# Start-up reschedule of the Strassen-style gated FFN kernel: step 0's outputs moved to the down-projection PSUM banks, early waits and element-wise work reordered across engines

A Trainium2 kernel in raw Bass, reviewed for correctness before it was run.

## The reference

~~~python
import numpy as np
import jax
import jax.numpy as jnp
def _softmax(x, axis=-1):
    return jax.nn.softmax(x, axis=axis)
def _gelu(x):
    return jax.nn.gelu(x, approximate=True)
def _silu(x):
    return jax.nn.silu(x)
def _sigmoid(x):
    return jax.nn.sigmoid(x)
def _layernorm(x, axis=-1, eps=1e-05):
    m = jnp.mean(x, axis=axis, keepdims=True)
    v = jnp.var(x, axis=axis, keepdims=True)
    return (x - m) / jnp.sqrt(v + eps)
def _scatter_add(tgt, idx, src, axis=0):
    return tgt.at[idx].add(src)
def _segment_sum(src, seg, n):
    return jax.ops.segment_sum(src, seg, n)
kernel_name = 'mk_cond_resid_d1_seqx_r2_c23976'
def setup_inputs(seed: int=0):
    np.random.seed(seed)
    _w = jnp.asarray
    def _rec_inputs():
        import jax
        import jax.numpy as jnp
        _rk = jax.random.key(seed)
        x = -0.0003929 + 0.9999 * jax.random.normal(jax.random.fold_in(_rk, 1), (8, 512, 512), jnp.float32)
        _lenS = 512 - jax.random.randint(jax.random.fold_in(_rk, 7), (8,), 0, max(1, 512 // 4) + 1, jnp.int32)
        _lenS2 = 512 - jax.random.randint(jax.random.fold_in(_rk, 8), (8,), 0, max(1, 512 // 4) + 1, jnp.int32)
        itok_B_0_2 = jax.random.randint(jax.random.fold_in(_rk, 11), (8,), 0, 3, jnp.int32)
        return (x, itok_B_0_2)
    x, itok_B_0_2 = _rec_inputs()
    def _L0_cond_setup():
        import jax, jax.numpy as jnp
        import numpy as np
        D_MODEL = 512
        D_FF = 2048
        N_EXPERTS = 5
        BATCH = 8
        SEQ = 1024
        def _gated_ffn(x, wi0, wi1, wo):
            g = jax.nn.gelu(x @ wi0, approximate=True)
            l = x @ wi1
            return g * l @ wo
        key = jax.random.key(seed)
        ks = jax.random.split(key, 12)
        s = 0.02
        inp = {'hidden_states': jax.random.normal(ks[0], (BATCH, SEQ, D_MODEL), jnp.float32), 'type_label': jax.random.randint(ks[1], (BATCH,), 0, N_EXPERTS, jnp.int32), 'Wi0': jax.random.normal(ks[2], (N_EXPERTS, D_MODEL, D_FF), jnp.float32) * s, 'Wi1': jax.random.normal(ks[3], (N_EXPERTS, D_MODEL, D_FF), jnp.float32) * s, 'Wo': jax.random.normal(ks[4], (N_EXPERTS, D_FF, D_MODEL), jnp.float32) * s, 'sWi0': jax.random.normal(ks[5], (D_MODEL, D_FF), jnp.float32) * s, 'sWi1': jax.random.normal(ks[6], (D_MODEL, D_FF), jnp.float32) * s, 'sWo': jax.random.normal(ks[7], (D_FF, D_MODEL), jnp.float32) * s, 'g0': jax.random.normal(ks[8], (2 * D_MODEL, D_MODEL), jnp.float32) * s, 'g1': jax.random.normal(ks[9], (D_MODEL, 2), jnp.float32) * s}
        return inp
    _L0_cond_all = _L0_cond_setup()
    _L0_cond_in = {k: v for k, v in _L0_cond_all.items() if k in ('Wi0', 'Wi1', 'Wo', 'sWi0', 'sWi1', 'sWo', 'g0', 'g1')}
    del _L0_cond_all
    return {'x': x, 'itok_B_0_2': itok_B_0_2, 'L0_cond_Wi0': _L0_cond_in['Wi0'], 'L0_cond_Wi1': _L0_cond_in['Wi1'], 'L0_cond_Wo': _L0_cond_in['Wo'], 'L0_cond_sWi0': _L0_cond_in['sWi0'], 'L0_cond_sWi1': _L0_cond_in['sWi1'], 'L0_cond_sWo': _L0_cond_in['sWo'], 'L0_cond_g0': _L0_cond_in['g0'], 'L0_cond_g1': _L0_cond_in['g1']}
def reference(x, itok_B_0_2, L0_cond_Wi0, L0_cond_Wi1, L0_cond_Wo, L0_cond_sWi0, L0_cond_sWi1, L0_cond_sWo, L0_cond_g0, L0_cond_g1):
    import jax
    import jax.numpy as jnp
    def _L0_cond_ref(hidden_states, type_label, Wi0, Wi1, Wo, sWi0, sWi1, sWo, g0, g1):
        import jax, jax.numpy as jnp
        import numpy as np
        D_MODEL = 512
        D_FF = 2048
        N_EXPERTS = 5
        BATCH = 8
        SEQ = 1024
        def _gated_ffn(x, wi0, wi1, wo):
            g = jax.nn.gelu(x @ wi0, approximate=True)
            l = x @ wi1
            return g * l @ wo
        share_out = _gated_ffn(hidden_states, sWi0, sWi1, sWo)
        wi0 = Wi0[type_label]
        wi1 = Wi1[type_label]
        wo = Wo[type_label]
        hg = jax.nn.gelu(jnp.einsum('bsd,bdf->bsf', hidden_states, wi0), approximate=True)
        hl = jnp.einsum('bsd,bdf->bsf', hidden_states, wi1)
        expert_out = jnp.einsum('bsf,bfd->bsd', hg * hl, wo)
        gate_in = jnp.concatenate([expert_out[:, 0], share_out[:, 0]], axis=-1)
        weights = jax.nn.softmax(jax.nn.relu(gate_in @ g0) @ g1, axis=-1)
        w0 = weights[:, 0][:, None, None]
        w1 = weights[:, 1][:, None, None]
        return expert_out * w0 + share_out * w1
    x = x + _L0_cond_ref(x, itok_B_0_2, L0_cond_Wi0, L0_cond_Wi1, L0_cond_Wo, L0_cond_sWi0, L0_cond_sWi1, L0_cond_sWo, L0_cond_g0, L0_cond_g1)
    return x
_drawn_inputs = setup_inputs
def setup_inputs(seed=0):
    import zlib
    import numpy as np
    out = dict(_drawn_inputs(seed))
    spreads = {}
    factors = {'L0_cond_g0': 8.0, 'L0_cond_g1': 8.0}
    for name, (base, spread) in spreads.items():
        noise = np.random.default_rng([zlib.crc32(name.encode()), seed]).standard_normal(out[name].shape)
        drawn = base * np.exp(spread * noise) if base else spread * noise
        out[name] = jnp.asarray(drawn.astype(out[name].dtype))
    for name, factor in factors.items():
        out[name] = (out[name] * factor).astype(out[name].dtype)
    return out
~~~

## The kernel before

This version passed the check below.

Parts that the change does not touch are left out, as marked.

~~~python
from contextlib import ExitStack
import concourse.bass as bass
from concourse import mybir
F32 = mybir.dt.float32
F32R = mybir.dt.float32r
I32 = mybir.dt.int32
ALU = mybir.AluOpType
ACT = mybir.ActivationFunctionType
AX = mybir.AxisListType
RADD = bass.bass_isa.ReduceOp.add
P = 128
HALF = 256
IDLE_MATMULS = 20
HI, LO = 0, 1
EXPERT, SHARED = 0, 1
GATE, LIN = 0, 1
P5, P1, P6, P2, P7, P3, P4 = range(7)
PRODUCTS = 7
GROUPS = [(0, 4), (4, 6), (6, 7)]
LAST_OF = (P2, P3, P4)
PASSES = [(LO, HI), (HI, LO), (HI, HI)]
STEPS = 8
PAIR_STEPS = 3 * STEPS
PAIR_TURNS = 4 * STEPS
# ... lines 25 to 55 left out
def build(nc, x_cols, x_rows, labels, experts, shared, g0_rows, g1_rows, out):
    BATCH, _, KC, TOK = x_cols.shape
    N_EXPERTS, CHUNKS, _, CHUNK_W = experts.shape
    D = KC * P
    MC = TOK // P
    WI = 2 * D
    NC = g0_rows.shape[1]
    PAIRS = BATCH // 2
    N_STEPS = PAIRS * PAIR_STEPS
    N_TURNS = PAIRS * PAIR_TURNS
    PAIR_ADDS = 2 * STEPS * MC
    assert CHUNK_W == WI + D and KC == 4 and MC == 4 and TOK == 2 * HALF and CHUNKS == 2 * STEPS and BATCH % 2 == 0
    with ExitStack() as ctx:
        def sb(name, shape, dt=F32):
            return ctx.enter_context(nc.sbuf_tensor(name, shape, dt))
        def sem(name):
            return ctx.enter_context(nc.semaphore(name))
# ... lines 73 to 104 left out
        LAST_ROWS = [(0, PRODUCTS - MC), (PRODUCTS - MC, MC)]
        last_hs = [t[:, 0:2, :, :, :].rearrange("p f a k t -> p f (a k t)") for t in a_op]
        e_out = x_src[:, 0:MC, :, :].rearrange("p m k t -> p m (k t)")
        def bank(name):
            return ctx.enter_context(nc.psum_tensor(name, [P, 512], F32))
        ps_pv = ctx.enter_context(nc.psum_tensor("ps_pv", [P, 2, 512], F32))
        ps_p5, ps_v = ps_pv[:, 0, :], ps_pv[:, 1, :]
        ps_c11 = bank("ps_c11")
        ps_c21 = bank("ps_c21")
        ps_out = [bank(f"ps_out{m}") for m in range(MC)]
        def halves(ps):
            return ps.rearrange("p (a t) -> p a t", a=2)
        w_loaded = [sem(f"w_loaded{s}") for s in range(2)]
        wo_loaded = sem("wo_loaded")
        first_a = {i: sem(f"first_a{i}") for i in (P1, P7, P2, P4)}
        first_b = {i: sem(f"first_b{i}") for i in (P1, P7, P2, P3)}
        x_loaded = sem("x_loaded")
        labels_loaded = sem("labels_loaded")
        gate_weights_loaded = sem("gate_weights_loaded")
# ... lines 124 to 169 left out
        A_PLACE = {(0, 0): P1, (0, 1): P2, (1, 0): P7, (1, 1): P4}
        B_PLACE = {(0, 0): P1, (0, 1): P7, (1, 0): P2, (1, 1): P3}
        @block.sync
        def _(sp):
# ... lines 174 to 223 left out
            def next_a(n):
                if n + 2 < N_STEPS:
# ... lines 226 to 230 left out
                    load_a(n + 2, 1, 0, done)
                    sp.wait_ge(a_ready, a_splits(n, 2))
                    load_a(n + 2, 1, 1, done)
            def next_wo(n):
# ... lines 235 to 237 left out
            def expert_pass(b, n0):
# ... lines 239 to 243 left out
                for c in range(STEPS):
# ... lines 245 to 257 left out
                    if c == 5:
                        if b == 0:
                            sp.wait_ge(x_ready, x_splits(0, 2))
                        else:
                            sp.wait_ge(mixed, b * 2)
# ... lines 263 to 277 left out
            for m in range(MC):
                sp.wait_ge(last_mixed, m + 1)
                sp.dma_start(out[BATCH - 1, :, m, :], s_out[:, 1, m, :]).then_inc(out_stored, 16)
            sp.wait_ge(out_stored, 16 * (BATCH - 1 + MC))
        @block.tensor
        def _(pe):
            def product(i, j, h, ps, start):
                for a in (GATE, LIN):
                    for k in range(2):
# ... lines 287 to 294 left out
                    for q, (ap, xp) in enumerate(PASSES):
                        mm = nc.tensor.matmul(ps, a_op[ap][:, i, a, k, :],
                                              x_op[xp][:, i, k, :, :].rearrange("p h t -> p (h t)"),
                                              start=(start and k == 0 and q == 0), stop=(k == 1 and q == 2),
                                              skip_group_check=True)
                return mm
            def down(m, s, start, stop, hidden):
                for f in range(2):
                    for q, (hp, wp) in enumerate(PASSES):
                        mm = nc.tensor.matmul(ps_out[m][:, :], hidden[hp][:, f, m * P:(m + 1) * P], wo[s][wp][:, f, :],
                                              start=(start and f == 0 and q == 0), stop=(stop and f == 1 and q == 2),
                                              skip_group_check=True)
                return mm
            hidden_of = [[t[:, h, :, :] for t in hs] for h in range(2)]
            def direct(i, j, ps, start, order):
                for q, (ap, xp, ready) in enumerate(order):
                    for done, count in ready:
                        pe.wait_ge(done, count)
                    for a in (GATE, LIN):
                        for k in range(2):
                            mm = nc.tensor.matmul(ps[:, a * HALF:(a + 1) * HALF], a_op[ap][:, i, a, k, :],
                                                  x_op[xp][:, j, k, 0, :],
                                                  start=(start and q == 0 and a == 0 and k == 0),
                                                  stop=(q == 2 and a == 1 and k == 1), skip_group_check=True)
                return mm
            def first_step():
                direct(P1, P1, ps_c11, True, [(HI, HI, [(a_hi_done, 1), (x_hi_done, 1)]), (HI, LO, [(x_ready, 1)]),
                                              (LO, HI, [(a_ready, 1)])])
                direct(P2, P2, ps_c11, False, [(HI, HI, [(a_hi_done, 2), (x_hi_done, 2)]), (HI, LO, [(x_ready, 2)]),
                                               (LO, HI, [(a_ready, 2)])]).then_inc(direct_done, 1)
                direct(P1, P7, ps_p5, True, [(HI, HI, [(x_hi_done, 3)]), (LO, HI, []), (HI, LO, [(x_ready, 3)])])
                direct(P2, P3, ps_p5, False, [(HI, HI, [(x_hi_done, 4)]), (LO, HI, []), (HI, LO, [(x_ready, 4)])]
                       ).then_inc(direct_done, 1)
                direct(P7, P1, ps_c21, True, [(HI, HI, [(a_hi_done, 3)]), (HI, LO, []), (LO, HI, [(a_ready, 3)])])
                direct(P4, P2, ps_c21, False, [(HI, HI, [(a_hi_done, 4)]), (HI, LO, []), (LO, HI, [(a_ready, 4)])]
                       ).then_inc(direct_done, 1)
                product(P7, P7, 0, ps_v, True)
                product(P4, P3, 0, ps_v, False).then_inc(direct_done, 1)
            def c11_taken(t):
                if is_gate(t):
                    pe.wait_ge(gelu_done, gelus(t) + 1)
                else:
                    pe.wait_ge(product_done, products(t) + 1)
            def expert_tile(m, b, n):
                c = n % STEPS
                if c == 0 and b % 2 == 1:
                    pe.wait_ge(added, (b // 2 + 1) * PAIR_ADDS - MC + (m + 1))
                elif c == 0 and b > 0:
                    pe.wait_ge(out_copied, (b - 1) * MC + (m + 1))
                down(m, n % 2, c == 0, c == STEPS - 1, hidden_of[0]).then_inc(down_done, 1)
            def shared_tile(m, h, b, n):
                row = n % STEPS * 2 + h
                if row == 0:
                    pe.wait_ge(out_copied, b * MC + (m + 1))
                else:
                    pe.wait_ge(added, b // 2 * PAIR_ADDS + row * MC - MC + (m + 1))
                down(m, n % 2, True, True, hidden_of[h]).then_inc(down_done, 1)
            def expert_step(n, c, b):
                t = first_turn(n)
                h = b % 2
                def operands(i):
                    if i in (P1, P7, P4):
                        pe.wait_ge(a_ready, 5 if n == 1 and i == P1 else a_splits(n, (P1, P7, P4).index(i)))
                    if n == 1 and i == P6:
                        pe.wait_ge(a_ready, a_splits(1, 0))
                    if n > 1 and c == 0 and i == P1:
                        pe.wait_ge(x_ready, x_splits(b, 2))
                    if n == 1 and i in (P5, P6, P7, P4):
                        pe.wait_ge(x_ready, {P5: 5, P6: 6, P7: 7, P4: 8}[i])
                operands(P1)
                c11_taken(t - 1)
                product(P1, P1, h, ps_c11, True).then_inc(p_done[P1], 1)
                operands(P5)
                if n == 1:
                    pe.wait_ge(product_done, 2)
                else:
                    pe.wait_ge(c12_done, t - 1)
                product(P5, P5, h, ps_p5, True).then_inc(p_done[P5], 1)
                operands(P6)
                pe.wait_ge(p1_copied, t)
                product(P6, P6, h, ps_v, False).then_inc(p_done[P6], 1)
                product(P2, P2, h, ps_c11, False).then_inc(p_done[P2], 1)
                operands(P7)
                pe.wait_ge(v_copied, t)
                product(P7, P7, h, ps_v, False).then_inc(p_done[P7], 1)
                product(P3, P3, h, ps_p5, False).then_inc(p_done[P3], 1)
                pe.wait_ge(hid_ready, n)
                pe.wait_ge(wo_ready, n)
                very_last = n == N_STEPS - 1
                if c == 0 and h == 1:
                    for hb in range(2):
                        for m in range(MC):
                            shared_tile(m, hb, b - 1, n - 1)
                else:
                    of = b - 1 if c == 0 else b
                    for m in range(2 if very_last else MC):
                        expert_tile(m, of, n - 1)
                operands(P4)
                pe.wait_ge(u_copied, t)
                product(P4, P4, h, ps_c21, False).then_inc(p_done[P4], 1)
                if very_last:
                    for m in range(2, MC):
                        expert_tile(m, b, n - 1)
            def shared_turn(n, c, b, a):
                t = first_turn(n) + a
                if a == GATE:
                    pe.wait_ge(a_ready, a_splits(n, 0))
                    if c == 0:
                        pe.wait_ge(x_ready, x_splits(b + 1, 2))
                c11_taken(t - 1)
                wide_product(P1, a, ps_c11[:, :], True).then_inc(p_done[P1], 1)
                pe.wait_ge(c12_done, t - 1)
                wide_product(P5, a, ps_p5, True).then_inc(p_done[P5], 1)
                pe.wait_ge(p1_copied, t)
                wide_product(P6, a, ps_v, False).then_inc(p_done[P6], 1)
                wide_product(P2, a, ps_c11[:, :], False).then_inc(p_done[P2], 1)
                if a == GATE:
                    pe.wait_ge(a_ready, a_splits(n, 1))
                pe.wait_ge(v_copied, t)
                wide_product(P7, a, ps_v, False).then_inc(p_done[P7], 1)
                wide_product(P3, a, ps_p5, False).then_inc(p_done[P3], 1)
                if a == (GATE if c > 0 else LIN):
                    pe.wait_ge(hid_ready, n)
# ... lines 418 to 423 left out
                if a == GATE:
                    pe.wait_ge(a_ready, a_splits(n, 2))
                pe.wait_ge(u_copied, t)
                wide_product(P4, a, ps_c21[:, :], False).then_inc(p_done[P4], 1)
            def expert_pass(b, n0):
                for c in range(1 if b == 0 else 0, STEPS):
                    expert_step(n0 + c, c, b)
            def shared_pass(b, n0):
                for c in range(STEPS):
                    shared_turn(n0 + c, c, b, GATE)
                    shared_turn(n0 + c, c, b, LIN)
            pe.wait_ge(idle_ready, 1)
            for i in range(IDLE_MATMULS):
                nc.tensor.matmul(ps_out[0][:, :], idle[:, 0:P], idle[:, :], start=True, stop=True)
            first_step()
            schedule(expert_pass, shared_pass)
            pe.wait_ge(wo_ready, N_STEPS)
            for m in range(MC):
                pe.wait_ge(hid_ready, N_STEPS if m == 0 else N_STEPS + 1)
                down(m, 1, False, True, last_hs).then_inc(last_down_done, 1)
        @block.scalar
        def _(sc):
            def a_hi(m, g):
                if m == 1:
                    sc.wait_ge(direct_done, 4)
                else:
                    sc.wait_ge(p_done[LAST_OF[g]], last_turn(m - 1))
                sc.wait_ge(sums_done, m * 3 - (1 if g == 0 else 0))
                i, j = GROUPS[g]
                nc.scalar.copy(a_op[HI][:, i:j, :, :, :], a_src[m % 2][:, i:j, :, :, :]).then_inc(a_hi_done, 1)
            def x_hi(b, g, t):
                if t > 0:
                    sc.wait_ge(p_done[P4], t)
                sc.wait_ge(x_sums_done, b * 4 + (3 if g == 0 else 4))
                i, j = GROUPS[g]
                nc.scalar.copy(x_op[HI][:, i:j, :, b % 2, :], x_src[:, i:j, :, :]).then_inc(x_hi_done, 1)
            def first_a_hi(i):
                sc.wait_ge(first_a[i], 16)
                nc.scalar.copy(a_op[HI][:, i, :, :, :], a_src[0][:, i, :, :, :]).then_inc(a_hi_done, 1)
            def second_a_hi(i):
                sc.wait_ge(direct_done, 2)
                sc.wait_ge(sums_done, i // 2 + 1)
                nc.scalar.copy(a_op[HI][:, i:i + 2, :, :, :], a_src[1][:, i:i + 2, :, :, :]).then_inc(a_hi_done, 1)
            def first_x_hi(i):
                if i in first_b:
                    sc.wait_ge(first_b[i], 16)
                nc.scalar.copy(x_op[HI][:, i, :, 0, :], x_src[:, i, :, :]).then_inc(x_hi_done, 1)
            def wo_hi(n):
                sc.wait_ge(wo_loaded, n * 32 + 32)
                if n > 1:
                    sc.wait_ge(down_done, downs(down_turn(n - 2)))
                nc.scalar.copy(wo[n % 2][HI][:, :, :], raw_wo[:, :, :]).then_inc(wo_hi_done, 1)
            def hid_hi(n):
                sc.wait_ge(product_done, products(last_turn(n) + 1))
                if n > 0:
                    sc.wait_ge(down_done, downs(down_turn(n - 1)))
                if is_wide(n):
                    nc.scalar.copy(hs[HI][:, :, :, :], act[:, :, :, :]).then_inc(hid_hi_done, 1)
                else:
                    nc.scalar.copy(hs[HI][:, 0, :, :], act[:, LIN, :, :]).then_inc(hid_hi_done, 1)
            def last_hid_hi(t0, t1):
                sc.wait_ge(product_done, products(N_TURNS))
                sc.wait_ge(p_done[P5], N_TURNS - 1)
                nc.scalar.copy(last_hs[HI][:, :, t0:t1], act[:, LIN, :, t0:t1]).then_inc(hid_hi_done, 1)
            def gelu(to, of):
                nc.scalar.activation(to, of, ACT.Gelu_apprx_tanh).then_inc(gelu_done, 1)
            def c21_gelu(t):
                if is_lin(t):
                    return
                if t > 0:
                    sc.wait_ge(p_done[P4], t)
                if is_gate(t):
                    gelu(act[:, :, 1, 0:HALF], halves(ps_c21[:, :]))
                else:
                    gelu(act[:, GATE, 1, 0:HALF], ps_c21[:, 0:HALF])
            def c21_taken(t):
                if is_gate(t):
                    sc.wait_ge(gelu_done, gelus(t) + 3)
                else:
                    sc.wait_ge(product_done, products(t) + 3)
            def copy_out(m, b, t):
                sc.wait_ge(down_done, downs(t) - MC + (m + 1))
                nc.scalar.copy(e_out[:, m, :], ps_out[m][:, :]).then_inc(out_copied, 1)
            def copies_out(b, t):
                sc.wait_ge(x_ready, x_splits(b + 1, 2))
                for m in range(MC):
                    copy_out(m, b, t)
            def first_step():
                for i in (P1, P2):
                    first_x_hi(i)
                    first_a_hi(i)
                for i in (P7, P3):
                    first_x_hi(i)
                for i in (P7, P4):
                    first_a_hi(i)
                sc.wait_ge(direct_done, 1)
                gelu(act[:, GATE, 0, 0:HALF], ps_c11[:, 0:HALF])
                for i, done in ((P5, 1), (P6, 2)):
                    sc.wait_ge(x_sums_done, done)
                    first_x_hi(i)
                second_a_hi(P5)
                second_a_hi(P6)
                sc.wait_ge(direct_done, 4)
                gelu(act[:, GATE, :, HALF:TOK], ps_pv[:, :, 0:HALF])
            def copy_p1(t):
                sc.wait_ge(p_done[P1], t)
                if t > 1:
                    sc.wait_ge(c22_done, t - 1)
                    sc.wait_ge(c12_done, t - 1)
                else:
                    sc.wait_ge(product_done, 2)
                nc.scalar.copy(ps_v, ps_c11[:, :]).then_inc(p1_copied, 1)
            def save_p5(t):
                sc.wait_ge(p_done[P5], t)
                nc.scalar.copy(p5[:, :, :], halves(ps_p5)).then_inc(p5_saved, 1)
            def copy_v(t):
                sc.wait_ge(p_done[P6], t)
                sc.wait_ge(p5_saved, t)
                nc.scalar.copy(ps_p5, ps_v).then_inc(v_copied, 1)
            def copy_u(t):
                sc.wait_ge(p_done[P7], t)
                c21_taken(t - 1)
                nc.scalar.copy(ps_c21[:, :], ps_v).then_inc(u_copied, 1)
            def expert_step(n, c, b):
                t = first_turn(n)
                very_last = n == N_STEPS - 1
                new_x = b < BATCH - 1
                t0 = t - c - 1
                c21_gelu(t - 1)
                copy_p1(t)
                if n == 1:
                    sc.wait_ge(x_sums_done, 3)
                    nc.scalar.copy(x_op[HI][:, P7, :, 0, :], x_src[:, P7, :, :]).then_inc(x_hi_done, 1)
                else:
                    hid_hi(n - 1)
                save_p5(t)
                if n == 1:
                    a_hi(1, 1)
                copy_v(t)
                if n == 1:
                    hid_hi(0)
                    wo_hi(0)
                a_hi(n, 2)
                if n == 1:
                    sc.wait_ge(x_sums_done, 4)
                    first_x_hi(P4)
                if new_x and c == STEPS - 1:
                    x_hi(b + 1, 1, t0)
                    x_hi(b + 1, 2, t0)
                sc.wait_ge(p_done[P2], t)
                if is_wide(n - 1):
                    sc.wait_ge(hid_ready, n)
                gelu(act[:, GATE, 0, 0:HALF], ps_c11[:, 0:HALF])
                copy_u(t)
# ... lines 578 to 591 left out
            def shared_gate(n, c, b):
# ... lines 593 to 598 left out
                a_hi(n, 2)
                sc.wait_ge(p_done[P2], t)
                sc.wait_ge(hid_ready, n)
                gelu(act[:, :, 0, 0:HALF], halves(ps_c11[:, :]))
# ... lines 603 to 627 left out
                    shared_gate(n0 + c, c, b)
                    shared_lin(n0 + c, c, b)
            first_step()
            schedule(expert_pass, shared_pass)
            c21_gelu(N_TURNS - 1)
            last_hid_hi(0, P)
            last_hid_hi(P, TOK)
            nc.scalar.activation(exp_warm[:, :], logits[:, 0:1], ACT.Exp)
            sc.wait_ge(last_down_done, 1)
            nc.scalar.copy(e_out[0:1, 0, :], ps_out[0][0:1, :]).then_inc(out_copied, 1)
            exponentials(BATCH - 1)
        @block.vector
        def _(dve):
            def lo(to, of, hi, done):
                nc.vector.tensor_tensor(to, of, hi.bitcast(F32), ALU.subtract).then_inc(done, 1)
            def weight_sums(m, i):
                s = m % 2
                def at(i):
                    return a_src[s][:, i, :, :, :].rearrange("p a k f -> p (a k f)")
                def pair(i, j):
                    return a_src[s][:, i:j + 1:j - i, :, :, :].rearrange("p q a k f -> p q (a k f)")
                if i == 0:
                    dve.wait_ge(w_loaded[s], (m + 1) // 2 * 64)
                    nc.vector.tensor_tensor(at(P5), at(P7), at(P4), ALU.add).then_inc(sums_done, 1)
                elif i == 1:
                    dve.wait_ge(sums_done, m * 3 - 2)
                    nc.vector.tensor_tensor(pair(P6, P7), pair(P5, P1), pair(P1, P7), ALU.subtract
                                            ).then_inc(sums_done, 1)
                else:
                    dve.wait_ge(sums_done, m * 3 - 1)
                    nc.vector.tensor_tensor(at(P3), at(P2), at(P6), ALU.subtract).then_inc(sums_done, 1)
            def a_lo(m, g):
                dve.wait_ge(a_hi_done, a_splits(m, g))
                i, j = GROUPS[g]
                lo(a_op[LO][:, i:j, :, :, :], a_src[m % 2][:, i:j, :, :, :], a_op[HI][:, i:j, :, :, :], a_ready)
            def x_lo(b, g):
                dve.wait_ge(x_hi_done, x_splits(b, g))
                i, j = GROUPS[g]
                h = b % 2
                lo(x_op[LO][:, i:j, :, h, :], x_src[:, i:j, :, :], x_op[HI][:, i:j, :, h, :], x_ready)
            def first_a_lo(i, count):
                dve.wait_ge(a_hi_done, count)
                lo(a_op[LO][:, i, :, :, :], a_src[0][:, i, :, :, :], a_op[HI][:, i, :, :, :], a_ready)
            def second_a_lo(i, count):
                dve.wait_ge(a_hi_done, count)
                lo(a_op[LO][:, i:i + 2, :, :, :], a_src[1][:, i:i + 2, :, :, :], a_op[HI][:, i:i + 2, :, :, :], a_ready)
            def first_x_lo(i, count):
                dve.wait_ge(x_hi_done, count)
                lo(x_op[LO][:, i, :, 0, :], x_src[:, i, :, :], x_op[HI][:, i, :, 0, :], x_ready)
            def difference(i, one, other):
                nc.vector.tensor_tensor(x_src[:, i, :, :], x_src[:, one, :, :], x_src[:, other, :, :], ALU.subtract
                                        ).then_inc(x_sums_done, 1)
            def wo_lo(n):
                dve.wait_ge(wo_hi_done, n + 1)
                lo(wo[n % 2][LO][:, :, :], raw_wo[:, :, :], wo[n % 2][HI][:, :, :], wo_ready)
# ... lines 683 to 688 left out
            def last_hid_lo(t0, t1, count):
                dve.wait_ge(hid_hi_done, count)
                lo(last_hs[LO][:, :, t0:t1], act[:, LIN, :, t0:t1], last_hs[HI][:, :, t0:t1], hid_ready)
            def c11_product(t):
                if is_lin(t):
                    dve.wait_ge(gelu_done, gelus(t - 1) + 1)
                    dve.wait_ge(p_done[P2], t)
                    nc.vector.tensor_tensor(act[:, :, 0, 0:HALF], act[:, :, 0, 0:HALF], halves(ps_c11[:, :]), ALU.mult
                                            ).then_inc(product_done, 1)
                else:
                    dve.wait_ge(gelu_done, gelus(t) + 1)
                    nc.vector.tensor_tensor(act[:, LIN, 0, 0:HALF], act[:, GATE, 0, 0:HALF], ps_c11[:, HALF:2 * HALF],
                                            ALU.mult).then_inc(product_done, 1)
            def c21_product(t):
                if is_gate(t):
                    return
                if is_lin(t):
                    dve.wait_ge(gelu_done, gelus(t))
                    dve.wait_ge(p_done[P4], t)
                    nc.vector.tensor_tensor(act[:, :, 1, 0:HALF], act[:, :, 1, 0:HALF], halves(ps_c21[:, :]), ALU.mult
                                            ).then_inc(product_done, 1)
                else:
                    dve.wait_ge(gelu_done, gelus(t) + 3)
                    nc.vector.tensor_tensor(act[:, LIN, 1, 0:HALF], act[:, GATE, 1, 0:HALF], ps_c21[:, HALF:2 * HALF],
                                            ALU.mult).then_inc(product_done, 1)
            def c22(t, to):
                dve.wait_ge(u_copied, t)
                dve.wait_ge(p5_saved, t)
                nc.vector.tensor_tensor(to, halves(ps_v), p5[:, :, :], ALU.add).then_inc(c22_done, 1)
            def c12(t, to):
                dve.wait_ge(p_done[P3], t)
                nc.vector.tensor_tensor(to, halves(ps_p5), p5[:, :, :], ALU.add).then_inc(c12_done, 1)
            def add_tile(m, h, b, n, t, skip):
                dve.wait_ge(down_done, downs(t) - skip - MC + (m + 1))
                to = s_out[:, h, m, :]
                if n % STEPS == 0:
                    if b > 0:
                        dve.wait_ge(out_stored, (b - 2 + h) * 16 + 16)
                    nc.vector.tensor_copy(to, ps_out[m][:, :]).then_inc(added, 1)
                else:
                    dve.wait_ge(added, b // 2 * PAIR_ADDS + (n % STEPS * 2 + h - 2) * MC + (m + 1))
                    nc.vector.tensor_tensor(to, to, ps_out[m][:, :], ALU.add).then_inc(added, 1)
            def first_step():
                for n, i in enumerate((P1, P2)):
                    first_x_lo(i, n + 1)
                    first_a_lo(i, n + 1)
                for n, i in enumerate((P7, P3)):
                    first_x_lo(i, n + 3)
                for n, i in enumerate((P7, P4)):
                    first_a_lo(i, n + 3)
                difference(P5, P7, P1)
                dve.wait_ge(x_sums_done, 1)
                difference(P6, P3, P5)
                first_x_lo(P5, 5)
                weight_sums(1, 0)
                weight_sums(1, 1)
                second_a_lo(P5, 5)
                first_x_lo(P6, 6)
                second_a_lo(P6, 6)
                weight_sums(1, 2)
                c11_product(0)
                dve.wait_ge(gelu_done, 2)
                nc.vector.tensor_tensor(act[:, LIN, :, HALF:TOK], act[:, GATE, :, HALF:TOK], ps_pv[:, :, HALF:2 * HALF],
                                        ALU.mult).then_inc(product_done, 1)
                first_x_lo(P7, 7)
                a_lo(1, 1)
            def expert_step(n, c, b):
                t = first_turn(n)
                very_last = n == N_STEPS - 1
                new_x = b < BATCH - 1
                after_shared = b % 2 == 1 and c == 0
                c21_product(t - 1)
                if n == 1:
                    hid_lo(0)
                    wo_lo(0)
                if not very_last:
                    weight_sums(n + 1, 0)
                    weight_sums(n + 1, 1)
                if n > 1:
                    hid_lo(n - 1)
                if not very_last:
                    weight_sums(n + 1, 2)
                a_lo(n, 2)
                if n == 1:
# ... lines 773 to 786 left out
                nc.vector.tensor_tensor(act[:, LIN, :, HALF:TOK], act[:, LIN, :, HALF:TOK], act[:, GATE, :, HALF:TOK],
                                        ALU.mult).then_inc(product_done, 1)
                if new_x and c == STEPS - 2:
                    x_lo(b + 1, 0)
# ... lines 791 to 830 left out
            def shared_lin(n, c, b):
                t = last_turn(n)
                c11_product(t)
                dve.wait_ge(product_done, products(t) + 1)
                c22(t, lin[:, :, 1, :])
                c12(t, lin[:, :, 0, :])
# ... lines 837 to 855 left out
            def gate_logits(b):
                dve.wait_ge(gate_prod_done, b * (2 * NC) + 2 * NC)
                nc.vector.tensor_scalar(gate_act[:, :], gate_sum[:, 1, :], 0.0, None, ALU.max).then_inc(gate_act_done, 1)
                dve.wait_ge(gate_act_done, b + 1)
                for c in range(2):
# ... lines 861 to 863 left out
            def shift_logits(b):
                dve.wait_ge(logits_done, b + 1)
                nc.vector.tensor_reduce(logit_max[:, :], logits[:, :], AX.X, ALU.max).then_inc(max_done, 1)
                dve.wait_ge(max_done, b + 1)
                nc.vector.tensor_scalar(logit_diff[:, :], logits[:, :], logit_max[:, 0:1], None, ALU.subtract
                                        ).then_inc(logits_shifted, 1)
            def gate_weights(b):
                dve.wait_ge(exp_done, b + 1)
                nc.vector.reciprocal(gate_inv[:, :], gate_den[:, :]).then_inc(weight_step, 1)
                dve.wait_ge(weight_step, b * 2 + 1)
                nc.vector.tensor_scalar(gate_w[:, :], gate_exp[:, :], gate_inv[:, 0:1], None, ALU.mult
                                        ).then_inc(weight_step, 1)
            def combine_shared(b):
                dve.wait_ge(weight_step, b * 2 + 2)
                dve.wait_ge(x_res_loaded, b * 16 + 16)
                dve.wait_ge(added, (b // 2 + 1) * PAIR_ADDS)
                to = s_out[:, b % 2, :, :]
                nc.vector.scalar_tensor_tensor(to, to, gate_w[:, SHARED:SHARED + 1], x_res[:, :, :], ALU.mult, ALU.add
# ... lines 882 to 889 left out
            def combine_expert(b):
                dve.wait_ge(mixed, b * 2 + 1)
                dve.wait_ge(out_copied, (b + 1) * MC)
                nc.vector.scalar_tensor_tensor(s_out[:, b % 2, :, :], e_out[:, :, :], gate_w[:, EXPERT:EXPERT + 1],
                                               s_out[:, b % 2, :, :], ALU.mult, ALU.add).then_inc(mixed, 1)
            def expert_pass(b, n0):
                for c in range(1 if b == 0 else 0, STEPS):
                    expert_step(n0 + c, c, b)
            def shared_pass(b, n0):
                for c in range(STEPS):
                    shared_gate(n0 + c, c, b)
                    shared_lin(n0 + c, c, b)
            nc.vector.memset(idle[:, :], 0.0).then_inc(idle_ready, 1)
            first_step()
            schedule(expert_pass, shared_pass)
            c21_product(N_TURNS - 1)
            last_hid_lo(0, P, N_STEPS)
            last_hid_lo(P, TOK, N_STEPS + 1)
            gate_half(BATCH - 1, 1)
            gate_logits(BATCH - 1)
            shift_logits(BATCH - 1)
            gate_weights(BATCH - 1)
            combine_last_shared()
            dve.wait_ge(mixed, BATCH * 2)
            for m in range(MC):
                dve.wait_ge(last_down_done, m + 1)
                nc.vector.scalar_tensor_tensor(s_out[:, 1, m, :], ps_out[m][:, :], gate_w[:, EXPERT:EXPERT + 1],
                                               s_out[:, 1, m, :], ALU.mult, ALU.add).then_inc(last_mixed, 1)
        @block.gpsimd
        def _(pool):
            def difference(i, one, other):
                nc.gpsimd.tensor_tensor(x_src[:, i, :, :], x_src[:, one, :, :], x_src[:, other, :, :], ALU.subtract
                                        ).then_inc(x_sums_done, 1)
            def moving_sums(b):
                pool.wait_ge(x_loaded, b * 64)
                difference(P5, P7, P1)
                pool.wait_ge(x_sums_done, b * 4 + 1)
                difference(P7, P3, P7)
                difference(P6, P3, P5)
                pool.wait_ge(x_sums_done, b * 4 + 3)
                difference(P4, P2, P6)
            def spread_shared(b):
                pool.wait_ge(added, (b // 2 + 1) * PAIR_ADDS - 2 * MC + b % 2 * MC + 1)
                nc.gpsimd.partition_broadcast(gate_row[:, 0, :], s_out[0:1, b % 2, 0, :]).then_inc(row_spread, 1)
            def spread_expert(b):
                pool.wait_ge(out_copied, b * MC + 1)
                nc.gpsimd.partition_broadcast(gate_row[:, 1, :], e_out[0:1, 0, :]).then_inc(row_spread, 1)
            def sum_logits(b):
                pool.wait_ge(logits_part_done, b * 2 + 2)
                nc.gpsimd.partition_all_reduce(logits[:, :], logit_part[:, :], P, RADD).then_inc(logits_done, 1)
            pool.wait_ge(x_ready, 3)
            pool.wait_ge(x_sums_done, 2)
            difference(P7, P3, P7)
            difference(P4, P2, P6)
            for b in range(BATCH):
                if b > 0:
                    spread_shared(b - 1)
                    spread_expert(b - 1)
                    sum_logits(b - 1)
                if b + 1 < BATCH:
                    moving_sums(b + 1)
            spread_shared(BATCH - 1)
            spread_expert(BATCH - 1)
            sum_logits(BATCH - 1)
def kernel(x, itok_B_0_2, L0_cond_Wi0, L0_cond_Wi1, L0_cond_Wo, L0_cond_sWi0, L0_cond_sWi1, L0_cond_sWo,
# ... lines 955 to 960 left out
    BATCH, TOK, D = x.shape
    E, _, F = L0_cond_Wi0.shape
    KC, MC, CHUNKS, NC = D // P, TOK // P, F // P, D // P
    def chunked(wi0, wi1, wo):
        n = wi0.shape[0]
        ups = [np.asarray(w).reshape(n, KC, P, CHUNKS, P).transpose(0, 3, 2, 1, 4).reshape(n, CHUNKS, P, D)
# ... lines 967 to 980 left out
    args = [nc.dram_tensor(name, a.shape, mb.dt.from_np(a.dtype), kind="ExternalInput").ap()
            for name, a in arrays.items()]
    out = nc.dram_tensor("out", by_row.shape, mb.dt.from_np(x.dtype), kind="ExternalOutput").ap()
# ... lines 984 to 987 left out
~~~

## The change

The change shortens the start of the kernel. The second-half products of step 0 are accumulated in the first two down-projection banks, which are idle then, so step 1 can use `ps_p5` and `ps_v` without waiting for step 0's activation. The four output banks become one tensor, `ps_outs`, so that two banks can be addressed together. The Gelu table is warmed early, and the first gelu, weight splits, `wo` split and moving-operand differences are reordered, with two differences moved from GpSimd to the Vector engine.

~~~diff
--- before.py
+++ after.py
@@ -110,9 +110,10 @@
         ps_pv = ctx.enter_context(nc.psum_tensor("ps_pv", [P, 2, 512], F32))
         ps_p5, ps_v = ps_pv[:, 0, :], ps_pv[:, 1, :]
         ps_c11 = bank("ps_c11")
         ps_c21 = bank("ps_c21")
-        ps_out = [bank(f"ps_out{m}") for m in range(MC)]
+        ps_outs = ctx.enter_context(nc.psum_tensor("ps_outs", [P, MC, 512], F32))
+        ps_out = [ps_outs[:, m, :] for m in range(MC)]
         def halves(ps):
             return ps.rearrange("p (a t) -> p a t", a=2)
         w_loaded = [sem(f"w_loaded{s}") for s in range(2)]
         wo_loaded = sem("wo_loaded")
@@ -300,9 +301,9 @@
                 return mm
             def down(m, s, start, stop, hidden):
                 for f in range(2):
                     for q, (hp, wp) in enumerate(PASSES):
-                        mm = nc.tensor.matmul(ps_out[m][:, :], hidden[hp][:, f, m * P:(m + 1) * P], wo[s][wp][:, f, :],
+                        mm = nc.tensor.matmul(ps_out[m], hidden[hp][:, f, m * P:(m + 1) * P], wo[s][wp][:, f, :],
                                               start=(start and f == 0 and q == 0), stop=(stop and f == 1 and q == 2),
                                               skip_group_check=True)
                 return mm
             hidden_of = [[t[:, h, :, :] for t in hs] for h in range(2)]
@@ -321,16 +322,16 @@
                 direct(P1, P1, ps_c11, True, [(HI, HI, [(a_hi_done, 1), (x_hi_done, 1)]), (HI, LO, [(x_ready, 1)]),
                                               (LO, HI, [(a_ready, 1)])])
                 direct(P2, P2, ps_c11, False, [(HI, HI, [(a_hi_done, 2), (x_hi_done, 2)]), (HI, LO, [(x_ready, 2)]),
                                                (LO, HI, [(a_ready, 2)])]).then_inc(direct_done, 1)
-                direct(P1, P7, ps_p5, True, [(HI, HI, [(x_hi_done, 3)]), (LO, HI, []), (HI, LO, [(x_ready, 3)])])
-                direct(P2, P3, ps_p5, False, [(HI, HI, [(x_hi_done, 4)]), (LO, HI, []), (HI, LO, [(x_ready, 4)])]
+                direct(P1, P7, ps_out[0], True, [(HI, HI, [(x_hi_done, 3)]), (LO, HI, []), (HI, LO, [(x_ready, 3)])])
+                direct(P2, P3, ps_out[0], False, [(HI, HI, [(x_hi_done, 4)]), (LO, HI, []), (HI, LO, [(x_ready, 4)])]
                        ).then_inc(direct_done, 1)
                 direct(P7, P1, ps_c21, True, [(HI, HI, [(a_hi_done, 3)]), (HI, LO, []), (LO, HI, [(a_ready, 3)])])
                 direct(P4, P2, ps_c21, False, [(HI, HI, [(a_hi_done, 4)]), (HI, LO, []), (LO, HI, [(a_ready, 4)])]
                        ).then_inc(direct_done, 1)
-                product(P7, P7, 0, ps_v, True)
-                product(P4, P3, 0, ps_v, False).then_inc(direct_done, 1)
+                product(P7, P7, 0, ps_out[1], True)
+                product(P4, P3, 0, ps_out[1], False).then_inc(direct_done, 1)
             def c11_taken(t):
                 if is_gate(t):
                     pe.wait_ge(gelu_done, gelus(t) + 1)
                 else:
@@ -364,11 +365,9 @@
                 operands(P1)
                 c11_taken(t - 1)
                 product(P1, P1, h, ps_c11, True).then_inc(p_done[P1], 1)
                 operands(P5)
-                if n == 1:
-                    pe.wait_ge(product_done, 2)
-                else:
+                if n > 1:
                     pe.wait_ge(c12_done, t - 1)
                 product(P5, P5, h, ps_p5, True).then_inc(p_done[P5], 1)
                 operands(P6)
                 pe.wait_ge(p1_copied, t)
@@ -385,8 +384,10 @@
                     for hb in range(2):
                         for m in range(MC):
                             shared_tile(m, hb, b - 1, n - 1)
                 else:
+                    if n == 1:
+                        pe.wait_ge(product_done, 2)
                     of = b - 1 if c == 0 else b
                     for m in range(2 if very_last else MC):
                         expert_tile(m, of, n - 1)
                 operands(P4)
@@ -433,9 +434,9 @@
                     shared_turn(n0 + c, c, b, GATE)
                     shared_turn(n0 + c, c, b, LIN)
             pe.wait_ge(idle_ready, 1)
             for i in range(IDLE_MATMULS):
-                nc.tensor.matmul(ps_out[0][:, :], idle[:, 0:P], idle[:, :], start=True, stop=True)
+                nc.tensor.matmul(ps_out[0], idle[:, 0:P], idle[:, :], start=True, stop=True)
             first_step()
             schedule(expert_pass, shared_pass)
             pe.wait_ge(wo_ready, N_STEPS)
             for m in range(MC):
@@ -502,37 +503,38 @@
                 else:
                     sc.wait_ge(product_done, products(t) + 3)
             def copy_out(m, b, t):
                 sc.wait_ge(down_done, downs(t) - MC + (m + 1))
-                nc.scalar.copy(e_out[:, m, :], ps_out[m][:, :]).then_inc(out_copied, 1)
+                nc.scalar.copy(e_out[:, m, :], ps_out[m]).then_inc(out_copied, 1)
             def copies_out(b, t):
                 sc.wait_ge(x_ready, x_splits(b + 1, 2))
                 for m in range(MC):
                     copy_out(m, b, t)
             def first_step():
+                sc.wait_ge(idle_ready, 1)
+                nc.scalar.activation(exp_warm[:, :], idle[:, 0:1], ACT.Gelu_apprx_tanh)
                 for i in (P1, P2):
                     first_x_hi(i)
                     first_a_hi(i)
                 for i in (P7, P3):
                     first_x_hi(i)
+                sc.wait_ge(direct_done, 1)
+                gelu(act[:, GATE, 0, 0:HALF], ps_c11[:, 0:HALF])
                 for i in (P7, P4):
                     first_a_hi(i)
-                sc.wait_ge(direct_done, 1)
-                gelu(act[:, GATE, 0, 0:HALF], ps_c11[:, 0:HALF])
                 for i, done in ((P5, 1), (P6, 2)):
                     sc.wait_ge(x_sums_done, done)
                     first_x_hi(i)
                 second_a_hi(P5)
                 second_a_hi(P6)
+                wo_hi(0)
                 sc.wait_ge(direct_done, 4)
                 gelu(act[:, GATE, :, HALF:TOK], ps_pv[:, :, 0:HALF])
             def copy_p1(t):
                 sc.wait_ge(p_done[P1], t)
                 if t > 1:
                     sc.wait_ge(c22_done, t - 1)
                     sc.wait_ge(c12_done, t - 1)
-                else:
-                    sc.wait_ge(product_done, 2)
                 nc.scalar.copy(ps_v, ps_c11[:, :]).then_inc(p1_copied, 1)
             def save_p5(t):
                 sc.wait_ge(p_done[P5], t)
                 nc.scalar.copy(p5[:, :, :], halves(ps_p5)).then_inc(p5_saved, 1)
@@ -551,22 +553,19 @@
                 t0 = t - c - 1
                 c21_gelu(t - 1)
                 copy_p1(t)
                 if n == 1:
-                    sc.wait_ge(x_sums_done, 3)
+                    a_hi(1, 1)
+                    sc.wait_ge(x_sums_done, 4)
                     nc.scalar.copy(x_op[HI][:, P7, :, 0, :], x_src[:, P7, :, :]).then_inc(x_hi_done, 1)
+                    save_p5(t)
+                    hid_hi(0)
                 else:
                     hid_hi(n - 1)
-                save_p5(t)
-                if n == 1:
-                    a_hi(1, 1)
+                    save_p5(t)
                 copy_v(t)
-                if n == 1:
-                    hid_hi(0)
-                    wo_hi(0)
                 a_hi(n, 2)
                 if n == 1:
-                    sc.wait_ge(x_sums_done, 4)
                     first_x_hi(P4)
                 if new_x and c == STEPS - 1:
                     x_hi(b + 1, 1, t0)
                     x_hi(b + 1, 2, t0)
@@ -633,9 +632,9 @@
             last_hid_hi(0, P)
             last_hid_hi(P, TOK)
             nc.scalar.activation(exp_warm[:, :], logits[:, 0:1], ACT.Exp)
             sc.wait_ge(last_down_done, 1)
-            nc.scalar.copy(e_out[0:1, 0, :], ps_out[0][0:1, :]).then_inc(out_copied, 1)
+            nc.scalar.copy(e_out[0:1, 0, :], ps_outs[0:1, 0, :]).then_inc(out_copied, 1)
             exponentials(BATCH - 1)
         @block.vector
         def _(dve):
             def lo(to, of, hi, done):
@@ -669,9 +668,10 @@
                 dve.wait_ge(a_hi_done, count)
                 lo(a_op[LO][:, i, :, :, :], a_src[0][:, i, :, :, :], a_op[HI][:, i, :, :, :], a_ready)
             def second_a_lo(i, count):
                 dve.wait_ge(a_hi_done, count)
-                lo(a_op[LO][:, i:i + 2, :, :, :], a_src[1][:, i:i + 2, :, :, :], a_op[HI][:, i:i + 2, :, :, :], a_ready)
+                lo(a_op[LO][:, i:i + 2, :, :, :], a_src[1][:, i:i + 2, :, :, :], a_op[HI][:, i:i + 2, :, :, :],
+                   a_ready)
             def first_x_lo(i, count):
                 dve.wait_ge(x_hi_done, count)
                 lo(x_op[LO][:, i, :, 0, :], x_src[:, i, :, :], x_op[HI][:, i, :, 0, :], x_ready)
             def difference(i, one, other):
@@ -723,45 +723,48 @@
                 to = s_out[:, h, m, :]
                 if n % STEPS == 0:
                     if b > 0:
                         dve.wait_ge(out_stored, (b - 2 + h) * 16 + 16)
-                    nc.vector.tensor_copy(to, ps_out[m][:, :]).then_inc(added, 1)
+                    nc.vector.tensor_copy(to, ps_out[m]).then_inc(added, 1)
                 else:
                     dve.wait_ge(added, b // 2 * PAIR_ADDS + (n % STEPS * 2 + h - 2) * MC + (m + 1))
-                    nc.vector.tensor_tensor(to, to, ps_out[m][:, :], ALU.add).then_inc(added, 1)
+                    nc.vector.tensor_tensor(to, to, ps_out[m], ALU.add).then_inc(added, 1)
             def first_step():
                 for n, i in enumerate((P1, P2)):
                     first_x_lo(i, n + 1)
                     first_a_lo(i, n + 1)
                 for n, i in enumerate((P7, P3)):
                     first_x_lo(i, n + 3)
+                difference(P5, P7, P1)
+                c11_product(0)
+                dve.wait_ge(x_sums_done, 1)
+                difference(P6, P3, P5)
                 for n, i in enumerate((P7, P4)):
                     first_a_lo(i, n + 3)
-                difference(P5, P7, P1)
-                dve.wait_ge(x_sums_done, 1)
-                difference(P6, P3, P5)
                 first_x_lo(P5, 5)
+                first_x_lo(P6, 6)
                 weight_sums(1, 0)
                 weight_sums(1, 1)
                 second_a_lo(P5, 5)
-                first_x_lo(P6, 6)
                 second_a_lo(P6, 6)
-                weight_sums(1, 2)
-                c11_product(0)
+                dve.wait_ge(x_sums_done, 2)
+                difference(P4, P2, P6)
                 dve.wait_ge(gelu_done, 2)
                 nc.vector.tensor_tensor(act[:, LIN, :, HALF:TOK], act[:, GATE, :, HALF:TOK], ps_pv[:, :, HALF:2 * HALF],
                                         ALU.mult).then_inc(product_done, 1)
-                first_x_lo(P7, 7)
-                a_lo(1, 1)
+                weight_sums(1, 2)
+                difference(P7, P3, P7)
             def expert_step(n, c, b):
                 t = first_turn(n)
                 very_last = n == N_STEPS - 1
                 new_x = b < BATCH - 1
                 after_shared = b % 2 == 1 and c == 0
                 c21_product(t - 1)
                 if n == 1:
+                    a_lo(1, 1)
+                    first_x_lo(P7, 7)
+                    wo_lo(0)
                     hid_lo(0)
-                    wo_lo(0)
                 if not very_last:
                     weight_sums(n + 1, 0)
                     weight_sums(n + 1, 1)
                 if n > 1:
@@ -912,9 +915,9 @@
             combine_last_shared()
             dve.wait_ge(mixed, BATCH * 2)
             for m in range(MC):
                 dve.wait_ge(last_down_done, m + 1)
-                nc.vector.scalar_tensor_tensor(s_out[:, 1, m, :], ps_out[m][:, :], gate_w[:, EXPERT:EXPERT + 1],
+                nc.vector.scalar_tensor_tensor(s_out[:, 1, m, :], ps_out[m], gate_w[:, EXPERT:EXPERT + 1],
                                                s_out[:, 1, m, :], ALU.mult, ALU.add).then_inc(last_mixed, 1)
         @block.gpsimd
         def _(pool):
             def difference(i, one, other):
@@ -936,12 +939,8 @@
                 nc.gpsimd.partition_broadcast(gate_row[:, 1, :], e_out[0:1, 0, :]).then_inc(row_spread, 1)
             def sum_logits(b):
                 pool.wait_ge(logits_part_done, b * 2 + 2)
                 nc.gpsimd.partition_all_reduce(logits[:, :], logit_part[:, :], P, RADD).then_inc(logits_done, 1)
-            pool.wait_ge(x_ready, 3)
-            pool.wait_ge(x_sums_done, 2)
-            difference(P7, P3, P7)
-            difference(P4, P2, P6)
             for b in range(BATCH):
                 if b > 0:
                     spread_shared(b - 1)
                     spread_expert(b - 1)
~~~

## The check

The check is the build for the chip, then a run in the instruction-level simulator with its race detector on. The run must end, and the outputs must be finite and agree with the reference within bounds. The ways it can end:

A. it passes
B. a data race: two accesses to the same memory (SBUF, PSUM or DRAM) that nothing orders, a PSUM bank conflict among them
C. a semaphore race: a wait that different increments can meet, or an increment or clear that is not ordered with a wait and can change what the wait sees
D. deadlock or hang: instructions wait on each other for ever, whether the build finds the cycle, the simulator stops, or the run times out
E. NaN or inf turns up in an output or on the way
F. wrong values: finite, but they differ from the reference by more than the check allows
G. a read of memory that was never written or still holds another tile's data, or an access out of bounds
H. the build refuses the kernel: no space, an operand or instruction that the hardware rules do not allow, or a check of the builder such as low-precision accumulation
I. the chip stops the program with an error

## The review, before the run

**Least trusted place: who reads step 0's second half.** The Tensor engine now writes it to `ps_out[0]` (`direct(P1, P7, ps_out[0], True, ...)`, `direct(P2, P3, ps_out[0], False, ...)`) and `ps_out[1]` (`product(P7, P7, 0, ps_out[1], True)` and its partner). The readers did not move:

- Scalar, after `direct_done` 4: `gelu(act[:, GATE, :, HALF:TOK], ps_pv[:, :, 0:HALF])`.
- Vector, after `gelu_done` 2: the multiply with `ps_pv[:, :, HALF:2 * HALF]`.

Has anything written `ps_pv` by then?
- The idle matmuls write `ps_out[0]`, and `first_step` on the Tensor engine writes only `ps_c11`, `ps_out[0]`, `ps_c21` and `ps_out[1]`.
- The first write of `ps_v` is `copy_p1(1)`, which follows this gelu in Scalar's own order. The `ps_v` half is therefore unwritten in every schedule.
- The first write of `ps_p5` is step 1's P5, behind a whole P1 product, so it probably comes later too.

The gelu reads never-written PSUM, which the simulator holds as NaN. The NaN goes into `act`, then `hs`, then batch 0's output. Step 0's real results in `ps_out[0:2]` are never read, and step 0's down products overwrite them.

**Races on the same banks.** The removed waits were right only if the readers had moved.
- P5 of n == 1 no longer waits for `product_done` 2. It needs `a_ready` 5, `x_ready` 5 and `product_done` 1, none of which follows the second gelu or the second multiply. Its write to `ps_p5` is unordered against both reads.
- `copy_p1(1)` lost `product_done` 2, so Scalar's write of `ps_v` is unordered against Vector's read.

Both conflicts surface after the gelu has already consumed NaN.

**Written bits of `ps_v`.** P6 and P7 accumulate onto Scalar-written data with start=False. Formerly `product(P7, P7, 0, ps_v, True)` set that bank's bits. Now no matmul in this kernel sets them before turn 1's P6. The Trainium skill's PSUM page says Scalar writes do not set these bits, and that a matmul without the start flag overwrites where the bit is clear. If the bits begin clear, turn 1 loses P1. This alone would leave finite wrong values even with the readers corrected.

**Checked and found safe**
- `ps_out` reuse: step 0's `expert_tile` calls wait for `product_done` 2, the right guard for the intended readers.
- `x_sums_done`: Vector alone makes 1 to 4 (P5, P6, P4, P7). Scalar waits for 4 before re-reading P7 and reading P4. GpSimd's first increment is 5, after `x_loaded` 64, and the batch 1 load follows `x_ready` 8.
- In-place P7: Scalar's copy of the old P7 precedes `x_hi_done` 3, which Vector has waited for; its other readers are earlier Vector work, which Vector's wait for `x_sums_done` 1 covers.
- Early first gelu: `direct_done` 1 needs only the P1 and P2 splits, already issued. `c11_product(0)` needs `gelu_done` 1. No cycle.
- `a_hi(1, 1)` needs `sums_done` 3, which follows Vector's wait for `gelu_done` 2, already issued by Scalar. No cycle.
- `a_ready` reaches 7 in `a_lo(1, 1)`, `x_ready` reaches 7 in `first_x_lo(P7, 7)`, and P7's operands wait for both.
- `wo_hi(0)` moves earlier and needs only `wo_loaded` 32; no visible load depends on a later step.
- The table warm-up reads `idle` after `idle_ready`; `exp_warm` is rewritten later by the same engine, behind its wait for `direct_done` 1, which the Tensor engine raises after waiting for `x_hi_done` 1, an increment that follows the warm-up.
- Shapes: each `ps_outs[:, m, :]` is one 2 KiB bank, eight banks in all as before. `ps_outs[0:1, 0, :]` is valid.

The run should fail in the first step. The earliest event is NaN entering through the gelu. The race report on `ps_pv` and a plain uninitialised-read report are the close alternatives.

A 1%, B 28%, C 1%, D 1%, E 38%, F 4%, G 25%, H 1%, I 1%
Forecast: E

## The result

The version read memory that it had not written, or went out of bounds.

~~~text
RuntimeError: Attempt to read data for psum tensor ps_pv (id: 1) accessed memory that's uninitialized
~~~

## The repair

A later version passed the same check. Against the failing version:

~~~diff
--- before.py
+++ after.py
@@ -429,19 +429,19 @@
             def expert_pass(b, n0):
                 for c in range(1 if b == 0 else 0, STEPS):
                     expert_step(n0 + c, c, b)
             def shared_pass(b, n0):
                 for c in range(STEPS):
                     shared_turn(n0 + c, c, b, GATE)
                     shared_turn(n0 + c, c, b, LIN)
             pe.wait_ge(idle_ready, 1)
             for i in range(IDLE_MATMULS):
-                nc.tensor.matmul(ps_out[0], idle[:, 0:P], idle[:, :], start=True, stop=True)
+                nc.tensor.matmul(ps_v, idle[:, 0:P], idle[:, :], start=True, stop=True)
             first_step()
             schedule(expert_pass, shared_pass)
             pe.wait_ge(wo_ready, N_STEPS)
             for m in range(MC):
                 pe.wait_ge(hid_ready, N_STEPS if m == 0 else N_STEPS + 1)
                 down(m, 1, False, True, last_hs).then_inc(last_down_done, 1)
         @block.scalar
         def _(sc):
             def a_hi(m, g):
@@ -522,19 +522,19 @@
                 for i in (P7, P4):
                     first_a_hi(i)
                 for i, done in ((P5, 1), (P6, 2)):
                     sc.wait_ge(x_sums_done, done)
                     first_x_hi(i)
                 second_a_hi(P5)
                 second_a_hi(P6)
                 wo_hi(0)
                 sc.wait_ge(direct_done, 4)
-                gelu(act[:, GATE, :, HALF:TOK], ps_pv[:, :, 0:HALF])
+                gelu(act[:, GATE, :, HALF:TOK], ps_outs[:, 0:2, 0:HALF])
             def copy_p1(t):
                 sc.wait_ge(p_done[P1], t)
                 if t > 1:
                     sc.wait_ge(c22_done, t - 1)
                     sc.wait_ge(c12_done, t - 1)
                 nc.scalar.copy(ps_v, ps_c11[:, :]).then_inc(p1_copied, 1)
             def save_p5(t):
                 sc.wait_ge(p_done[P5], t)
                 nc.scalar.copy(p5[:, :, :], halves(ps_p5)).then_inc(p5_saved, 1)
@@ -743,19 +743,19 @@
                 first_x_lo(P5, 5)
                 first_x_lo(P6, 6)
                 weight_sums(1, 0)
                 weight_sums(1, 1)
                 second_a_lo(P5, 5)
                 second_a_lo(P6, 6)
                 dve.wait_ge(x_sums_done, 2)
                 difference(P4, P2, P6)
                 dve.wait_ge(gelu_done, 2)
-                nc.vector.tensor_tensor(act[:, LIN, :, HALF:TOK], act[:, GATE, :, HALF:TOK], ps_pv[:, :, HALF:2 * HALF],
+                nc.vector.tensor_tensor(act[:, LIN, :, HALF:TOK], act[:, GATE, :, HALF:TOK], ps_outs[:, 0:2, HALF:2 * HALF],
                                         ALU.mult).then_inc(product_done, 1)
                 weight_sums(1, 2)
                 difference(P7, P3, P7)
             def expert_step(n, c, b):
                 t = first_turn(n)
                 very_last = n == N_STEPS - 1
                 new_x = b < BATCH - 1
                 after_shared = b % 2 == 1 and c == 0
                 c21_product(t - 1)
~~~

## Which parts matter

Each of these was run through the same check:

- only the part of the repair at lines 438 to 438 (from `nc.tensor.matmul(ps_out[0], idle[:, 0:P], idle[:, :], start=True, stop`) of the failing version: read memory that it had not written, or went out of bounds ("RuntimeError: Attempt to read data for psum tensor ps_pv (id: 1) accessed memory that's partially uninitialized")
- only the part of the repair at lines 531 to 531 (from `gelu(act[:, GATE, :, HALF:TOK], ps_pv[:, :, 0:HALF])`) of the failing version: read memory that it had not written, or went out of bounds, as before
- only the part of the repair at lines 752 to 752 (from `nc.vector.tensor_tensor(act[:, LIN, :, HALF:TOK], act[:, GATE, :, HALF`) of the failing version: read memory that it had not written, or went out of bounds, as before
- the repair without its part at lines 531 to 531 (from `gelu(act[:, GATE, :, HALF:TOK], ps_pv[:, :, 0:HALF])`) of the failing version: read memory that it had not written, or went out of bounds ("RuntimeError: Attempt to read data for psum tensor ps_pv (id: 1) accessed memory that's partially uninitialized")
- the repair without its part at lines 752 to 752 (from `nc.vector.tensor_tensor(act[:, LIN, :, HALF:TOK], act[:, GATE, :, HALF`) of the failing version: read memory that it had not written, or went out of bounds ("RuntimeError: Attempt to read data for psum tensor ps_pv (id: 1) accessed memory that's partially uninitialized")

## Why

**The fault.** The change moved the writers of step 0's second-half results and left both readers on the old banks. The Tensor engine now accumulates into `ps_out[0]` (`direct(P1, P7, ps_out[0], True, ...)`, `direct(P2, P3, ps_out[0], False, ...)`) and into `ps_out[1]` (`product(P7, P7, 0, ps_out[1], True)` and the P4/P3 product after it). Two instructions still look for step 0's second half in the tensor `ps_pv`:

- Scalar: `gelu(act[:, GATE, :, HALF:TOK], ps_pv[:, :, 0:HALF])`
- Vector: the multiply with `ps_pv[:, :, HALF:2 * HALF]`

**How the message comes about.** In `first_step` the Tensor engine writes only `ps_c11`, `ps_out[0]`, `ps_c21` and `ps_out[1]`, and the idle matmuls write `ps_out[0]`. The first write of `ps_v` is `copy_p1(1)`, which comes after the gelu in Scalar's own order. The first write of `ps_p5` is step 1's P5, behind the P1 product.

The gelu waits for `direct_done` 4 and then reads two banks that nothing has filled. The Vector multiply waits for `gelu_done` 2, which this gelu supplies, so the gelu is the first of the two to read. The tool names the tensor, not the instruction; that the gelu raised the message is read from this order.

**What the runs of parts show.**

- Line 438 alone points the idle matmuls at `ps_v`. The message becomes "partially uninitialized": one of the two banks is now written and `ps_p5` still is not.
- Line 531 alone moves the gelu and still fails. The multiply is left as the reader of `ps_pv`.
- Line 752 alone moves the multiply and still fails. The gelu is left.
- The repair without 531, or without 752, fails with "partially uninitialized".

Both reader lines are therefore needed. They cure the fault: `ps_outs[:, 0:2, ...]` is where the products are, and the step 0 `expert_tile` calls already wait for `product_done` 2 before overwriting those banks.

**The third line.** Line 438 does not cure the bad read, and its zeros would be wrong data for the gelu. Its likely purpose is different. Turn 1's P6 uses `start=False` on `ps_v` after Scalar has copied P1 there. The Trainium skill's PSUM page says Scalar writes do not set the written bits and that a matmul without the start flag overwrites where the bit is clear. Earlier, `product(P7, P7, 0, ps_v, True)` set those bits; in the repair the idle matmuls do. The repair without line 438 was not run, so whether this check needs it is not settled.

**What has nothing to do with the failure.** The repair does not restore the deleted `product_done` 2 waits on P5 and in `copy_p1`, and it passes with the race detector on. Once the readers are moved, those waits have no step 0 read of `ps_pv` left to protect. The reordered splits, the differences moved to Vector and the table warm-up also stay as they were.

**Not settled.** The two runs marked "as before" do not print their message, so whether it said "partially" is unknown. Whether the races on `ps_pv` would have been reported without the read refusal is not run.

## On a chip

A chip would be harmed, without this report: the Trainium skill's PSUM page says PSUM data persists from earlier kernels and reads 0.0 in the first kernel of a fresh process. The gelu and the multiply would take such stale bytes or zeros in place of step 0's second-half results, so batch 0 would come out wrong. By the code, step 1's P5 write is also unordered with both reads, and `copy_p1(1)` with the multiply; whether they would overlap in time on a chip is not shown.

## The review in hindsight

The review named the cause: writers moved to `ps_out[0]` and `ps_out[1]`, both readers left on `ps_pv`. It chose E at 38% over G at 25%.

The step that went wrong is "The gelu reads never-written PSUM, which the simulator holds as NaN. The NaN goes into `act`, then `hs`, then batch 0's output." It assumed without checking that the read would be allowed and its value carried on. The read comes before any NaN can spread, and the run stopped at the read. The review's own sentence "The `ps_v` half is therefore unwritten in every schedule" already described a read of memory that was never written, which is letter G in so many words. It listed "a plain uninitialised-read report" only as a close alternative.

Its guess that `ps_p5` was still unwritten too fits the runs: writing `ps_v` alone changed the message to "partially uninitialized".

Its judgement that the removed waits "were right only if the readers had moved" is borne out by the repair, which moves the readers and leaves the waits out. Its concern about the written bits of `ps_v` fits the repair's change to the idle matmuls, though the repair without that line was not run.

## What to carry to other kernels

When a result is moved to another PSUM bank, list every instruction on every engine that reads that result from the old bank and move each one; here, moving either reader alone still failed. A wait that may be dropped after such a move is safe to drop only once no reader of the moved result is left on the old bank.

Here, filling one of the two old banks with something changed the message from "uninitialized" to "partially uninitialized" and put no right data there. Also check whether the moved matmul was the one that set the written bits for a later accumulation onto data copied in by Scalar.
